# A change to a kernel

A Trainium2 kernel in raw Bass. Each change is traced through the code before it is run; then its result is given, and at the end why.

## The inputs

From the reference program:

~~~python
kernel_name = 'mk_xattn_ffn_d1_seqx_r4_1e1269'
~~~

The reference program's inputs, by name, type and shape:

~~~text
x: float32 [4, 512, 512]
ctx_512: float32 [4, 512, 128]
L0_xattn_W0: float32 [8, 128, 64]
L0_xattn_a_self0: float32 [8, 64]
L0_xattn_a_neigh0: float32 [8, 64]
L0_xattn_b0: float32 [8, 64]
L0_xattn_W1: float32 [8, 512, 64]
L0_xattn_a_self1: float32 [8, 64]
L0_xattn_a_neigh1: float32 [8, 64]
L0_xattn_b1: float32 [8, 64]
L0_ffn_gate_up_proj: float32 [4, 512, 1024]
L0_ffn_down_proj: float32 [4, 512, 512]
~~~

## The kernel

This version passes the check below. Parts that the changes do not touch are left out, as marked.

~~~python
from contextlib import ExitStack
import concourse.bass as bass
from concourse import mybir
F32 = mybir.dt.float32
F32R = mybir.dt.float32r
BF16 = mybir.dt.bfloat16
I32 = mybir.dt.int32
U32 = mybir.dt.uint32
ALU = mybir.AluOpType
ACT = mybir.ActivationFunctionType
AX = mybir.AxisListType
RMAX = bass.bass_isa.ReduceOp.max
RSUM = bass.bass_isa.ReduceOp.add
P = 128
RING = 9
HEXP = 4
YB = 3
WARM = 8
HI, LO = 0, 1
TERMS = ((HI, HI), (HI, LO), (LO, HI))
LN_EPS = 1e-5
MASK = 1e10
ROUNDINGS = 2.0 ** -20
UNDERFLOW = 110.0
GENERAL_SIGNALS = (
# ... lines 26 to 34 left out
    def __init__(self, nc, gen, sems, bank, dram, sizes):
        self.nc, self.t, self.s, self.bank, self.dram = nc, gen, sems, bank, dram
        self.B, self.N, self.D, self.F_IN, self.H, self.FO, self.E, self.KC, self.DI = sizes
        self.loads = (4, self.KC + 3)
    def layer_no(self, b, layer):
        return b * 2 + layer
    def head_no(self, b, layer, h):
        return b * (2 * self.H) + h + layer * self.H
    def unit(self, b, layer, h, e):
        return b * (2 * self.H * self.E) + h * self.E + (layer * self.H * self.E + e)
    def chunk_no(self, b, layer, c):
        return b * (1 + self.KC) + layer + c
# ... lines 47 to 160 left out
            def adj(e):
                return (t["x"][:, e, :].rearrange("p (g r) -> p g r", r=E),
                        t["mask"][:, e, :, :].rearrange("p r g -> p g r"), s["adj"])
# ... lines 164 to 226 left out
            def free():
                dve.wait_ge(s["turned"], 1 + g * KC + B * (1 + KC))
# ... lines 229 to 318 left out
def build(nc, x, ctx, W0, a_self0, a_neigh0, b0, W1, a_self1, a_neigh1, b1, gate_up, down, out,
          ctx_t, W0_t, W1_t, b0_t, b1_t, gate_up_t, down_t):
    B, N, D = x.shape
    F_IN = ctx.shape[2]
    H, _, FO = W0.shape
    E = gate_up.shape[0]
    KC = D // P
    DI = down.shape[1]
# ... lines 327 to 331 left out
    y_table = [nc.dram_tensor(f"y_table{b}", [N, D], F32).ap() for b in range(B)]
    f_table = [nc.dram_tensor(f"f_table{b}", [N, 1], U32).ap() for b in range(B)]
    y_rows = [table.rearrange("(g t) d -> t g d", t=E) for table in y_table]
    f_rows = [table.rearrange("(g e) o -> g (e o)", e=E) for table in f_table]
    with ExitStack() as stack:
        def sem(name):
            return stack.enter_context(nc.semaphore(name))
        def sb_in(where):
            return lambda name, shape, dt=F32: where.enter_context(nc.sbuf_tensor(name, shape, dt))
# ... lines 341 to 346 left out
        ctxT = sb("ctxT", [P, B, N])
        W0_f = sb("W0_f", [P, D])
        after_W0 = sb("after_W0", [P, 5 * D])
        xn = sb("xn", [P, B, D])
# ... lines 351 to 356 left out
        ones = sb("ones", [P, 1])
        b0_col = sb("b0_col", [P, KC])
        b0_neg = sb("b0_neg", [P, KC])
        minus_one = sb("minus_one", [P, 1])
        top8 = sb("top8", [P, B, E, 8])
        found = sb("found", [P, B, E, 8], U32)
        f_row = sb("f_row", [P, B, E], U32)
        ff_row = sb("ff_row", [P, B, E], U32)
        xmv = sb("xmv", [P, B * E, 2])
        x2stat = sb("x2stat", [P, E, B, 6])
        x2mv = sb("x2mv", [P, E, B, 2])
        rstd = sb("rstd", [P, E, B])
        xrstd = sb("xrstd", [P, B * E])
        veps = sb("veps", [P, E, B])
        xveps = sb("xveps", [P, B * E])
        minus_half = sb("minus_half", [P, B * E])
        rowmax = sb("rowmax", [P, 4])
        allmax = sb("allmax", [P, 4])
        rowsum = sb("rowsum", [P, 1 + KC])
        allsum = sb("allsum", [P, 1 + KC])
        colsum = sb("colsum", [P, 1])
        bound = sb("bound", [P, 6])
        gap = sb("gap", [P, B * E])
        lead = sb("lead", [P, B * E])
        sure = sb("sure", [P, B * E])
        sure_n = sb("sure_n", [P, 1])
        flag = sb("flag", [1, 1], I32)
        xstat = x2stat
        hT = acts
        xnT = acts
        W1p = wide
        inner_parts = wide
        sil = hexp
        a_abs = yexp[0:H, 1, 0:4 * FO].rearrange("p (j o) -> p j o", j=4)
        main.close()
        BEFORE_WIDE = B * E * D + 4 * KC * D
        BEFORE_CTX = BEFORE_WIDE + 2 * KC * D + 4 * RING * D
        raw = ExitStack()
        sb = sb_in(raw)
        sb("raw_before", [P, BEFORE_WIDE])
        wide_raw = sb("wide_raw", [P, KC, 2, D])
        ring_raw = sb("ring_raw", [P, RING, 2, 2 * D])
        raw.close()
        first = ExitStack()
        sb = sb_in(first)
        sb("first_before", [P, BEFORE_CTX])
        first_parts = sb("first_parts", [P, 2, KC, 2, P], F32R)
        first_sil = sb("first_sil", [P, 2, D])
        first_xnT = sb("first_xnT", [P, 2, KC, 2, P], F32R)
        first.close()
        gsb = sb_in(stack)
        gen = {
            "x": gsb("gen_x", [P, E, D]),
            "mask": gsb("gen_mask", [P, E, E, P]),
            "ctx": gsb("gen_ctx", [P, E, F_IN]),
            "W": gsb("gen_W", [P, KC, D]),
            "a": gsb("gen_a", [P, 2, D]),
            "bias": gsb("gen_bias", [P, D]),
            "inT": gsb("gen_inT", [P, KC, N]),
            "feat": gsb("gen_feat", [P, E, D]),
            "prod": gsb("gen_prod", [P, D]),
            "score": gsb("gen_score", [P, 2, E, H]),
            "diag": gsb("gen_diag", [P, E, P]),
            "z": gsb("gen_z", [P, N]),
            "leaky": gsb("gen_leaky", [P, N]),
            "logit": gsb("gen_logit", [P, N]),
            "prob": gsb("gen_prob", [P, N]),
            "probT": gsb("gen_probT", [P, E, P]),
            "row": gsb("gen_row", [P, 4]),
            "att": gsb("gen_att", [P, E, D]),
            "exp": gsb("gen_exp", [P, E, D]),
            "ident": gsb("gen_ident", [P, P]),
            "ones": gsb("gen_ones", [P, P]),
            "stat": gsb("gen_stat", [P, E, 6]),
            "mv": gsb("gen_mv", [P, E, 2]),
            "veps": gsb("gen_veps", [P, E]),
            "rstd": gsb("gen_rstd", [P, E]),
            "power": gsb("gen_power", [P, E]),
            "gate_up": gsb("gen_gate_up", [P, KC, D2]),
            "down": gsb("gen_down", [P, KC, D]),
            "xn": gsb("gen_xn", [P, B, D]),
            "silu": gsb("gen_silu", [P, D]),
            "inner": gsb("gen_inner", [P, KC, B * P]),
        }
        bank = [stack.enter_context(nc.psum_tensor(f"bank{i}", [P, 512], F32)) for i in range(8)]
        Z_BANK = (0, 1, 2, 3, 4, 5, 6, 1, 4, 7, 6, 0, 4, 6, 3, 7)
        Y_BANK = (7, 0, 2, 3, 5, 1, 2, 3, 7, 5, 0, 1, 2, 6, 5, 0)
        XN_BANK = (4, 3, 3, 3, 2, 5, 3, 4, 4, 5, 1, 2, 6, 4, 3, 0)
        GATE_BANK = (4, 7, 5, 6, 2, 5, 2, 3, 3, 2, 7, 4, 6, 3, 3, 7)
        UP_BANK = (1, 2, 0, 0, 6, 0, 6, 0, 0, 6, 2, 0, 5, 6, 0, 1)
        IN_BANK = (6, 1, 1, 3)
        DOWN_BANK = (4, 7, 1, 7, 4, 7, 5, 1, 7, 1, 4, 2, 5, 4, 6, 3)
        SURE_BANK = 0
        x_loaded = [sem(f"x_loaded{b}") for b in range(B)]
        ctx_loaded = [sem(f"ctx_loaded{b}") for b in range(B)]
        w_loaded = [sem(f"w_loaded{f}") for f in range(3)]
        b0_loaded = sem("b0_loaded")
        b0_made = sem("b0_made")
        b1_loaded = sem("b1_loaded")
        ring_loaded = [sem(f"ring_loaded{s}") for s in range(RING)]
        y_stored = [sem(f"y_stored{t}") for t in range(E)]
        f_stored = [sem(f"f_stored{b}") for b in range(B)]
        ff_loaded = [[sem(f"ff_loaded{b}_{v}") for v in range(2)] for b in range(B)]
        gathered = [[sem(f"gathered{b}_{v}") for v in range(2)] for b in range(B)]
        again_loaded = sem("again_loaded")
        out_stored = sem("out_stored")
        consts_made = sem("consts_made")
        warm_done = sem("warm_done")
        b1_made = sem("b1_made")
        w_hi = sem("w_hi")
        w_lo = sem("w_lo")
        r_hi = sem("r_hi")
        r_lo = sem("r_lo")
        r_lo_dve = sem("r_lo_dve")
        h_done = sem("h_done")
        h_exp = sem("h_exp")
        h_neg = sem("h_neg")
        h_rest = sem("h_rest")
        h_made = sem("h_made")
        h_hi = sem("h_hi")
        h_lo = sem("h_lo")
        h_lo_pool = sem("h_lo_pool")
        y_seeded = sem("y_seeded")
        y_done = sem("y_done")
        y_exp = sem("y_exp")
        y_made = sem("y_made")
        top_found = sem("top_found")
        row_found = sem("row_found")
        f_made = sem("f_made")
        xstat_made = sem("xstat_made")
        xmv_made = sem("xmv_made")
        x2stat_made = sem("x2stat_made")
        x2mv_made = sem("x2mv_made")
        rstd_made = sem("rstd_made")
        xn_made = sem("xn_made")
        xn_turned = sem("xn_turned")
        xnT_hi = sem("xnT_hi")
        xnT_lo = sem("xnT_lo")
        gate_done = sem("gate_done")
        up_done = sem("up_done")
        silu_made = sem("silu_made")
        in_made = sem("in_made")
        in_hi = sem("in_hi")
        first_in_lo = sem("first_in_lo")
        in_lo = sem("in_lo")
        in_lo_dve = sem("in_lo_dve")
        in_read = sem("in_read")
        in_turned = sem("in_turned")
        down_done = sem("down_done")
        out_made = sem("out_made")
        small_made = sem("small_made")
        all_made = sem("all_made")
        bound_step = sem("bound_step")
        sure_made = sem("sure_made")
        sure_counted = sem("sure_counted")
        flag_made = sem("flag_made")
        W1_v = W1.rearrange("h (c p) o -> p c h o", p=P)
        GU_v = gate_up.rearrange("e (k p) d -> e p k d", p=P)
        DN_v = down.rearrange("e (i p) d -> e p i d", p=P)
        FIRST_KINDS = (("G", 0), ("G", 1), ("G", 2), ("G", 3), ("D", 0), ("D", 1))
        KINDS = (("G", 0), ("G", 1), ("D", 0), ("G", 2), ("G", 3), ("D", 1))
        PER_E = len(KINDS)
        def kind_of(r):
            return (KINDS if r >= PER_E else FIRST_KINDS)[r % PER_E]
        def gu_ring(e, c):
            return PER_E * e + (KINDS if e else FIRST_KINDS).index(("G", c))
        def dn_ring(e, j):
            return PER_E * e + (KINDS if e else FIRST_KINDS).index(("D", j))
        R_LO_DVE = (1, 3, 5, 6, 7, 8, 11, 15, 19, 20, 23)
        H_LO_DVE = (0, 1, 2, 3, 9, 10, 14, 15)
        IN_LO_DVE = (4, 5, 6, 7, 8, 9, 10, 11)
        BELOW_DVE = (0, 2)
        def wait_r_lo(engine, r):
            if r in R_LO_DVE:
                engine.wait_ge(r_lo_dve, R_LO_DVE.index(r) + 1)
            else:
                engine.wait_ge(r_lo, r + 1 - sum(g < r for g in R_LO_DVE))
        def wait_h_lo(engine, n):
            if n in H_LO_DVE:
                engine.wait_ge(h_lo, H_LO_DVE.index(n) + 1)
            else:
                engine.wait_ge(h_lo_pool, n + 1 - sum(g < n for g in H_LO_DVE))
        def wait_in_lo(engine, n):
            if n in IN_LO_DVE:
                engine.wait_ge(in_lo_dve, IN_LO_DVE.index(n) + 1)
            else:
                engine.wait_ge(in_lo, n - KC + 1 - sum(g < n for g in IN_LO_DVE))
        gen_sems = {name: sem("gen_" + name) for name in GENERAL_SIGNALS}
        general = General(nc, gen, gen_sems, bank, dict(
            x=x_rows, ctx=ctx_rows, W0=W0, a_self0=a_self0, a_neigh0=a_neigh0, b0=b0, W1=W1_v, a_self1=a_self1,
            a_neigh1=a_neigh1, b1=b1, gate_up=GU_v, down=DN_v, out=out), (B, N, D, F_IN, H, FO, E, KC, DI))
        def unless_sure(engine, program):
            engine.wait_ge(flag_made, 1)
            n_sure = engine.value_load(flag[0:1, 0:1])
            with engine.If(n_sure < B * N):
                engine.wait_ge(out_stored, 16 * B * E)
                program(engine)
        def unless_sure_hinted(engine, program, mark):
            engine.wait_ge(flag_made, 1)
            n_sure = engine.value_load(flag[0:1, 0:1])
            name = f"general_{nc.next_id()}"
            engine.br_lt(n_sure, B * N, on_true=name + "_run", on_false=name + "_end").branch_hint(mark)
            with nc.body(name + "_run", valid_engines=[engine.engine]):
                engine.wait_ge(out_stored, 16 * B * E)
                program(engine)
                engine.br(name + "_end")
            nc.switch_bb(name + "_end")
        block = stack.enter_context(nc.Block(no_gpsimd_drain=True))
        @block.sync
        def _(sp):
            def load_ctx(b):
                sp.dma_start(ctxT[:, b, :], ctx_t[b]).then_inc(ctx_loaded[b], 16)
            def load_b1(_):
                sp.dma_start(b1_rows[:, :], b1_t).then_inc(b1_loaded, 16)
            def load_w(f):
                sp.dma_start(wide_raw[:, 2 * f - 2:2 * f, LO, :], W1_t[f - 1]).then_inc(w_loaded[f], 16)
            def load_x(b):
                sp.dma_start(x_sb[:, b, :, :], x_rows[b]).then_inc(x_loaded[b], 16)
            def load_r(r):
                if r >= RING:
                    e, (kind, c) = (r - RING) // PER_E, kind_of(r - RING)
                    if kind == "G":
                        sp.wait_ge(up_done, KC * e + (c + 1 if e else KC))
                    elif c == 0 and e:
                        sp.wait_ge(in_read, (KC - 1) * (e - 1) + 2)
                    else:
                        sp.wait_ge(down_done, B * (e + 1))
                kind, c = kind_of(r)
                src = gate_up_t[r // PER_E, c] if kind == "G" else down_t[r // PER_E, c]
                sp.dma_start(ring_raw[:, r % RING, LO, :], src).then_inc(ring_loaded[r % RING], 16)
            def store_y(n):
                sp.wait_ge(y_made, n + 1)
                sp.dma_start(y_rows[n // E][n % E], val[:, n % E, :]).then_inc(y_stored[n % E], 16)
            def store_f(b):
                sp.wait_ge(f_made, E * (b + 1))
                sp.dma_start(f_rows[b], f_row[:, b, :]).then_inc(f_stored[b], 16)
            def store_out(e, b):
                sp.wait_ge(out_made, B * e + b + 1)
                sp.dma_start(out_rows[b, e], x_sb[:, b, e, :]).then_inc(out_stored, 16)
            def again_ctx():
                for t in range(E):
                    sp.wait_ge(y_stored[t], 16 * B)
                sp.dma_start(val[:, :, :].rearrange("p b (t f) -> p b t f", t=E),
                             ctx_rows.rearrange("b g t f -> g b t f")).then_inc(again_loaded, 16)
            def again_w():
                sp.wait_ge(small_made, 1)
                sp.wait_ge(y_made, B * E)
                sp.dma_start(val[:, 0:2, :], W1_t[0]).then_inc(again_loaded, 16)
                sp.dma_start(val[:, 2:4, :], W1_t[1]).then_inc(again_loaded, 16)
                sp.dma_start(yexp[:, 0, :], W0_t).then_inc(again_loaded, 16)
                for j, a in enumerate((a_self0, a_neigh0, a_self1, a_neigh1)):
                    sp.dma_start(a_abs[:, j, :], a).then_inc(again_loaded, 16)
            def again_x(b):
                if b == 0:
                    sp.wait_ge(small_made, 6)
                else:
                    sp.wait_ge(xstat_made, E * b)
                sp.dma_start(val[:, :, :], x_rows[b]).then_inc(again_loaded, 16)
            load_ctx(0)
            load_w(1)
            load_b1(0)
            load_ctx(1)
            load_x(0)
            load_ctx(3)
            load_w(2)
            load_x(1)
            load_r(0)
            load_r(5)
            load_ctx(2)
            load_r(1)
            load_r(4)
            load_r(2)
            load_x(3)
            load_r(3)
            load_x(2)
            store_f(0)
            store_y(0)
            store_y(1)
            store_y(2)
            load_r(7)
            store_y(3)
            store_y(4)
            store_f(1)
            store_y(5)
            store_y(6)
            store_y(7)
            load_r(6)
            store_y(8)
            store_y(9)
            store_f(2)
            store_y(10)
            store_y(11)
            load_r(8)
            store_y(12)
            store_f(3)
            store_y(13)
            store_y(14)
            store_y(15)
            store_out(0, 0)
            again_ctx()
            load_r(9)
# ... lines 658 to 705 left out
            def r_low(r):
                pool.wait_ge(r_hi, r + 1)
                nc.gpsimd.tensor_tensor(ring[:, r % RING, LO, :], ring_raw[:, r % RING, LO, :],
                                        ring[:, r % RING, HI, :].bitcast(F32), ALU.subtract).then_inc(r_lo, 1)
            def h_low(b, c):
                n = KC * b + c
                pool.wait_ge(h_hi, n + 1)
                nc.gpsimd.tensor_tensor(hT[:, b % 2, c, LO, :], hexp[:, n % HEXP, :],
                                        hT[:, b % 2, c, HI, :].bitcast(F32), ALU.subtract).then_inc(h_lo_pool, 1)
            def follow(b, e):
                pool.wait_ge(f_stored[b], 16)
                if e >= 2:
                    pool.wait_ge(ff_loaded[b][e % 2], 16)
                nc.gpsimd.indirect_dma_start(
                    out=ff_row[:, b, e:e + 1], out_offset=None, in_=f_table[b][:, :],
                    in_offset=bass.IndirectOffsetOnAxis(ap=f_row[:, b, e:e + 1], axis=0))\
                    .then_inc(ff_loaded[b][e % 2], 16)
            def gather(b, e):
                for t in range(E):
                    pool.wait_ge(y_stored[t], 16 * (b + 1))
                pool.wait_ge(ff_loaded[b][e % 2], 16 * (e // 2 + 1))
                pool.wait_ge(row_found, E * b + e + 1)
                if e >= 2:
                    pool.wait_ge(x2stat_made, B * (e - 2) + b + 1)
                nc.gpsimd.indirect_dma_start(
                    out=x_sb[:, b, e, :], out_offset=None, in_=y_table[b][:, :],
                    in_offset=bass.IndirectOffsetOnAxis(ap=ff_row[:, b, e:e + 1], axis=0),
                    compute_op=ALU.add).then_inc(gathered[b][e % 2], 16)
            def x2_inverse(e, b):
                last = b + 1 if e == 0 else b + 2
                pool.wait_ge(x2mv_made, 2 * (B * e + last))
                nc.gpsimd.tensor_tensor(rstd[:, e, b:last], veps[:, e, b:last], minus_half[:, b:last], ALU.pow)\
                    .then_inc(rstd_made, 1)
            def inner_low(e, c):
                n = KC * e + c
                pool.wait_ge(in_hi, n + 1)
                nc.gpsimd.tensor_tensor(inner_parts[:, c, LO, :], sil[:, c, :],
                                        inner_parts[:, c, HI, :].bitcast(F32), ALU.subtract).then_inc(in_lo, 1)
            def x_inverse():
                pool.wait_ge(xmv_made, B * E + 1)
                nc.gpsimd.tensor_tensor(xrstd[:, :], xveps[:, :], minus_half[:, :], ALU.pow).then_inc(xmv_made, 1)
            def all_maxima():
                pool.wait_ge(small_made, 6)
                nc.gpsimd.partition_all_reduce(allmax[:, :], rowmax[:, :], P, RMAX).then_inc(all_made, 1)
                nc.gpsimd.partition_all_reduce(allsum[:, :], rowsum[:, :], P, RSUM).then_inc(all_made, 1)
# ... lines 751 to 765 left out
            gather(1, 0)
            h_low(3, 0)
            h_low(3, 1)
            gather(1, 1)
            gather(0, 1)
            follow(2, 0)
            x2_inverse(0, 1)
            follow(2, 1)
            follow(0, 3)
            gather(2, 0)
            gather(0, 2)
            follow(1, 2)
            r_low(4)
            x2_inverse(0, 2)
            follow(3, 0)
            follow(3, 1)
            follow(1, 3)
            gather(3, 0)
            gather(3, 1)
            gather(2, 1)
            x2_inverse(0, 3)
            gather(1, 2)
            follow(2, 2)
            x2_inverse(1, 0)
            follow(2, 3)
            follow(3, 2)
            x2_inverse(1, 2)
            gather(2, 2)
            gather(3, 2)
            x2_inverse(2, 0)
            gather(0, 3)
            gather(2, 3)
            r_low(9)
            x2_inverse(2, 2)
            gather(1, 3)
            follow(3, 3)
            r_low(10)
            gather(3, 3)
            x2_inverse(3, 0)
            r_low(12)
            r_low(13)
            r_low(14)
            r_low(16)
            r_low(17)
            x2_inverse(3, 2)
            r_low(18)
            all_maxima()
            r_low(21)
            r_low(22)
            inner_low(3, 0)
            inner_low(3, 1)
            x_inverse()
            inner_low(3, 2)
            inner_low(3, 3)
            unless_sure(pool, general.gpsimd)
        @block.scalar
        def _(act):
            def w_high(f):
                act.wait_ge(w_loaded[f], 16)
                nc.scalar.mul(W1p[:, 2 * f - 2:2 * f, HI, :], wide_raw[:, 2 * f - 2:2 * f, LO, :], -1.0)\
                    .then_inc(w_hi, 1)
            def r_high(r):
                act.wait_ge(ring_loaded[r % RING], 16 * (r // RING + 1))
                nc.scalar.copy(ring[:, r % RING, HI, :], ring_raw[:, r % RING, LO, :]).then_inc(r_hi, 1)
            def h_exp_of(b, c):
                n = KC * b + c
                act.wait_ge(h_done, n + 1)
                if n >= HEXP:
                    wait_h_lo(act, n - HEXP)
                nc.scalar.activation(hexp[:, n % HEXP, :], bank[Z_BANK[n]][:, :], ACT.Exp, bias=b0_col[:, c:c + 1])\
                    .then_inc(h_exp, 1)
            def h_below(b, c):
                n = KC * b + c
                act.wait_ge(h_exp, n + 1)
                nc.scalar.activation(hexp[:, n % HEXP, :], hexp[:, n % HEXP, :], ACT.Relu, bias=ones[:, 0:1],
                                     scale=-1.0).then_inc(h_rest, 1)
            def h_high(b, c):
                n = KC * b + c
                act.wait_ge(h_made, n + 1)
                if b >= 2:
                    act.wait_ge(y_done, E * (b - 1))
                if n in BELOW_DVE:
                    nc.scalar.mul(hT[:, b % 2, c, HI, :], hexp[:, n % HEXP, :], -1.0).then_inc(h_hi, 1)
                else:
                    nc.scalar.copy(hT[:, b % 2, c, HI, :], hexp[:, n % HEXP, :]).then_inc(h_hi, 1)
            def seed(n):
                if n == 0:
                    act.wait_ge(warm_done, WARM)
                    act.wait_ge(b1_loaded, 16)
                    nc.scalar.activation(b1_rows[:, :], b1_rows[:, :], ACT.Identity, bias=ones[:, 0:1])\
                        .then_inc(b1_made, 1)
                    act.wait_ge(b1_made, 1)
                nc.scalar.copy(bank[Y_BANK[n]][:, :], b1_rows[:, :]).then_inc(y_seeded, 1)
            def y_exp_of(n):
                act.wait_ge(y_done, n + 1)
                if n >= YB:
                    act.wait_ge(y_made, n - YB + 1)
                nc.scalar.activation(yexp[:, n % YB, :], bank[Y_BANK[n]][:, :], ACT.Exp, bias=minus_one[:, 0:1])\
                    .then_inc(y_exp, 1)
            def turned_xn(e, b):
                n = B * e + b
                act.wait_ge(xn_turned, n + 1)
                turned = bank[XN_BANK[n]][:, :].rearrange("p (k g) -> p k g", k=KC)
                if e == 0:
                    if b >= 2:
                        act.wait_ge(up_done, b - 1)
                    nc.scalar.copy(first_xnT[:, b % 2, :, HI, :], turned).then_inc(xnT_hi, 1)
                else:
                    if e == 1:
                        act.wait_ge(y_done, E * (B - 1))
                    if e == 2:
                        act.wait_ge(y_done, E * B)
                    if e == 3:
                        act.wait_ge(up_done, 2 * KC)
                    nc.scalar.copy(xnT[:, (e - 1) % 2, :, HI, b * P:(b + 1) * P], turned).then_inc(xnT_hi, 1)
            def first_silu(b):
                act.wait_ge(gate_done, b + 1)
                if b == 1:
                    act.wait_ge(h_done, KC * B)
                if b >= 2:
                    act.wait_ge(in_turned, b - 1)
                nc.scalar.activation(first_sil[:, 1 - b % 2, :], bank[GATE_BANK[b]][:, :], ACT.Silu)\
                    .then_inc(silu_made, 1)
            def first_inner_high(b):
                act.wait_ge(in_turned, b + 1)
                if b == 0:
                    act.wait_ge(h_done, KC * B)
                if b >= 2:
                    act.wait_ge(down_done, b - 1)
                nc.scalar.copy(first_parts[:, b % 2, :, HI, :],
                               bank[IN_BANK[b]][:, :].rearrange("p (c g) -> p c g", c=KC)).then_inc(in_hi, 1)
            def silu_of(e, c):
                n = KC * e + c
                act.wait_ge(gate_done, n + 1)
                if e > 1:
                    wait_in_lo(act, n - KC)
                elif c == 0:
                    act.wait_ge(h_lo, len(H_LO_DVE))
                    act.wait_ge(h_lo_pool, KC * B - len(H_LO_DVE))
                nc.scalar.activation(sil[:, c, :], bank[GATE_BANK[n]][:, :], ACT.Silu).then_inc(silu_made, 1)
            def inner_high(e, c):
                n = KC * e + c
                act.wait_ge(in_made, n + 1)
                if e == 1:
                    act.wait_ge(y_done, E * B)
                elif c < KC - 1:
                    act.wait_ge(in_read, (KC - 1) * (e - 2) + c + 1)
                else:
                    act.wait_ge(down_done, B * e)
                nc.scalar.copy(inner_parts[:, c, HI, :], sil[:, c, :]).then_inc(in_hi, 1)
            act.dma_start(W0_f[:, :], W0_t).then_inc(w_loaded[0], 16)
            act.dma_start(b0_col[:, :], b0_t).then_inc(b0_loaded, 16)
            act.wait_ge(consts_made, 5)
            nc.scalar.activation(colsum[:, :], ones[:, :], ACT.Exp)
            act.wait_ge(b0_loaded, 16)
            nc.scalar.mul(b0_neg[:, :], b0_col[:, :], -1.0).then_inc(b0_made, 1)
            w_high(1)
            h_exp_of(0, 0)
            h_exp_of(0, 1)
            h_exp_of(0, 2)
            h_below(0, 1)
            h_exp_of(0, 3)
            h_high(0, 0)
            seed(0)
            act.wait_ge(h_made, 1)
            seed(1)
            h_high(0, 1)
            h_below(0, 3)
            act.wait_ge(h_made, 3)
            seed(2)
            w_high(2)
            act.wait_ge(h_made, 4)
            seed(3)
            h_exp_of(1, 0)
            h_high(0, 2)
            h_below(1, 0)
            h_high(0, 3)
            h_exp_of(1, 1)
            h_exp_of(1, 2)
            r_high(0)
            h_below(1, 1)
            y_exp_of(0)
            h_exp_of(1, 3)
            h_below(1, 2)
            h_high(1, 0)
            h_below(1, 3)
            h_high(1, 1)
            act.wait_ge(h_made, 6)
            seed(4)
            y_exp_of(1)
            y_exp_of(2)
            h_high(1, 2)
            act.wait_ge(h_made, 8)
            seed(5)
            h_exp_of(2, 0)
            y_exp_of(3)
            act.wait_ge(y_made, 3)
            seed(6)
            r_high(1)
            h_high(1, 3)
            h_below(2, 0)
            act.wait_ge(y_made, 4)
            seed(7)
            h_exp_of(2, 1)
            r_high(2)
            h_below(2, 1)
            h_exp_of(2, 2)
            y_exp_of(4)
            h_high(2, 0)
            h_below(2, 2)
            h_high(2, 1)
            act.wait_ge(h_made, 10)
            seed(8)
            h_exp_of(2, 3)
            act.wait_ge(y_made, 5)
            seed(9)
            h_below(2, 3)
            h_high(2, 2)
            y_exp_of(5)
            h_high(2, 3)
            act.wait_ge(h_made, 12)
            seed(10)
            y_exp_of(6)
            h_exp_of(3, 0)
            y_exp_of(7)
            h_exp_of(3, 1)
            act.wait_ge(y_made, 6)
            seed(11)
            h_below(3, 0)
            h_below(3, 1)
            act.wait_ge(y_made, 7)
            seed(12)
            y_exp_of(8)
            y_exp_of(9)
            h_high(3, 0)
            h_high(3, 1)
            h_exp_of(3, 2)
            y_exp_of(10)
            act.wait_ge(h_made, 14)
            seed(13)
            r_high(3)
            act.wait_ge(y_made, 10)
            seed(14)
            h_below(3, 2)
            y_exp_of(11)
            turned_xn(0, 0)
            act.wait_ge(y_made, 11)
            seed(15)
            h_exp_of(3, 3)
            r_high(4)
            h_below(3, 3)
            h_high(3, 2)
            r_high(5)
            h_high(3, 3)
            turned_xn(0, 1)
            y_exp_of(12)
            y_exp_of(13)
            y_exp_of(14)
            y_exp_of(15)
            first_silu(0)
            r_high(6)
            turned_xn(0, 2)
            first_inner_high(0)
            first_silu(1)
            r_high(7)
            r_high(8)
            first_silu(2)
            first_inner_high(1)
            turned_xn(0, 3)
            turned_xn(1, 0)
            turned_xn(1, 1)
            turned_xn(1, 2)
            first_inner_high(2)
            turned_xn(1, 3)
            first_silu(3)
            first_inner_high(3)
            r_high(9)
            silu_of(1, 0)
            r_high(10)
            turned_xn(2, 0)
            inner_high(1, 0)
            silu_of(1, 1)
            r_high(11)
            silu_of(1, 2)
            r_high(12)
            inner_high(1, 1)
            turned_xn(2, 1)
            turned_xn(2, 2)
            inner_high(1, 2)
            turned_xn(2, 3)
            silu_of(1, 3)
            inner_high(1, 3)
            r_high(13)
            r_high(14)
            r_high(15)
            turned_xn(3, 0)
            r_high(16)
            silu_of(2, 0)
            r_high(17)
            silu_of(2, 1)
            turned_xn(3, 1)
# ... lines 1067 to 1091 left out
            def w_low(f):
                dve.wait_ge(w_hi, f)
                cols = slice(2 * f - 2, 2 * f)
                nc.vector.scalar_tensor_tensor(W1p[:, cols, LO, :], wide_raw[:, cols, LO, :], -1.0,
                                               W1p[:, cols, HI, :].bitcast(F32), ALU.mult, ALU.subtract)\
                    .then_inc(w_lo, 1)
            def r_low(r):
                dve.wait_ge(r_hi, r + 1)
                nc.vector.tensor_tensor(ring[:, r % RING, LO, :], ring_raw[:, r % RING, LO, :],
                                        ring[:, r % RING, HI, :].bitcast(F32), ALU.subtract).then_inc(r_lo_dve, 1)
            def h_below(b, c):
                n = KC * b + c
                dve.wait_ge(h_exp, n + 1)
                nc.vector.tensor_scalar(hexp[:, n % HEXP, :], hexp[:, n % HEXP, :], 1.0, -1.0, ALU.min, ALU.add)\
                    .then_inc(h_neg, 1)
# ... lines 1107 to 1120 left out
            def h_low(b, c):
                n = KC * b + c
                dve.wait_ge(h_hi, n + 1)
                if n in BELOW_DVE:
                    nc.vector.scalar_tensor_tensor(hT[:, b % 2, c, LO, :], hexp[:, n % HEXP, :], -1.0,
                                                   hT[:, b % 2, c, HI, :].bitcast(F32), ALU.mult, ALU.subtract)\
                        .then_inc(h_lo, 1)
                else:
                    nc.vector.tensor_tensor(hT[:, b % 2, c, LO, :], hexp[:, n % HEXP, :],
                                            hT[:, b % 2, c, HI, :].bitcast(F32), ALU.subtract).then_inc(h_lo, 1)
            def y_value(n):
                dve.wait_ge(y_exp, n + 1)
                if n >= E:
                    dve.wait_ge(y_stored[n % E], 16 * (n // E))
                nc.vector.scalar_tensor_tensor(val[:, n % E, :], yexp[:, n % YB, :], 1.0, bank[Y_BANK[n]][:, :],
                                               ALU.min, ALU.max).then_inc(y_made, 1)
            def find_top(b, e):
                if e == 0:
                    dve.wait_ge(x_loaded[b], 16)
                nc.vector.max(top8[:, b, e, :], x_sb[:, b, e, :]).then_inc(top_found, 1)
            def find_row(b, e):
                dve.wait_ge(top_found, E * b + e + 1)
                nc.vector.max_index(found[:, b, e, :], top8[:, b, e, :], x_sb[:, b, e, :]).then_inc(row_found, 1)
            def rows(b):
                dve.wait_ge(row_found, E * (b + 1))
                for e in range(E):
                    nc.vector.tensor_scalar(f_row[:, b, e:e + 1], found[:, b, e, 0:1], float(N - 1), None,
                                            ALU.min).then_inc(f_made, 1)
            def x2_stats(e, b):
                dve.wait_ge(gathered[b][e % 2], 16 * (e // 2 + 1))
                nc.vector.bn_stats(x2stat[:, e, b, :], x_sb[:, b, e, :]).then_inc(x2stat_made, 1)
            def x2_moments(e, b):
                dve.wait_ge(x2stat_made, B * e + b + 1)
                nc.vector.bn_aggr(x2mv[:, e, b, :], x2stat[:, e, b, :]).then_inc(x2mv_made, 1)
                dve.wait_ge(x2mv_made, 2 * (B * e + b) + 1)
                nc.vector.tensor_scalar(veps[:, e, b:b + 1], x2mv[:, e, b, 1:2], LN_EPS, None, ALU.add)\
                    .then_inc(x2mv_made, 1)
            def normalize(e, b):
                dve.wait_ge(rstd_made, b + 1 if e == 0 else B + 2 * (e - 1) + b // 2 + 1)
                if e > 0:
                    dve.wait_ge(xn_turned, B * (e - 1) + b + 1)
                nc.vector.tensor_scalar(xn[:, b, :], x_sb[:, b, e, :], x2mv[:, e, b, 0:1], rstd[:, e, b:b + 1],
                                        ALU.subtract, ALU.mult).then_inc(xn_made, 1)
            def turned_low(e, b):
                n = B * e + b
                dve.wait_ge(xnT_hi, n + 1)
                turned = bank[XN_BANK[n]][:, :].rearrange("p (k g) -> p k g", k=KC)
                parts = first_xnT[:, b % 2, :, :, :] if e == 0 else xnT[:, (e - 1) % 2, :, :, b * P:(b + 1) * P]
                nc.vector.tensor_tensor(parts[:, :, LO, :], turned, parts[:, :, HI, :].bitcast(F32), ALU.subtract)\
                    .then_inc(xnT_lo, 1)
            def first_inner(b):
                dve.wait_ge(silu_made, b + 1)
                dve.wait_ge(up_done, b + 1)
                nc.vector.tensor_tensor(first_sil[:, 1 - b % 2, :], bank[UP_BANK[b]][:, :], first_sil[:, 1 - b % 2, :],
                                        ALU.mult).then_inc(in_made, 1)
            def first_inner_low(b):
                dve.wait_ge(in_hi, b + 1)
                nc.vector.tensor_tensor(first_parts[:, b % 2, :, LO, :],
                                        bank[IN_BANK[b]][:, :].rearrange("p (c g) -> p c g", c=KC),
                                        first_parts[:, b % 2, :, HI, :].bitcast(F32), ALU.subtract)\
                    .then_inc(first_in_lo, 1)
            def inner(e, c):
                n = KC * e + c
                dve.wait_ge(silu_made, n + 1)
                dve.wait_ge(up_done, n + 1)
                nc.vector.tensor_tensor(sil[:, c, :], bank[UP_BANK[n]][:, :], sil[:, c, :], ALU.mult)\
                    .then_inc(in_made, 1)
            def inner_low(e, c):
                n = KC * e + c
                dve.wait_ge(in_hi, n + 1)
                nc.vector.tensor_tensor(inner_parts[:, c, LO, :], sil[:, c, :],
                                        inner_parts[:, c, HI, :].bitcast(F32), ALU.subtract).then_inc(in_lo_dve, 1)
            def output(e, b):
                n = B * e + b
                dve.wait_ge(down_done, n + 1)
                dve.wait_ge(xn_made, n + 1)
                nc.vector.scalar_tensor_tensor(x_sb[:, b, e, :], x_sb[:, b, e, :], 1.0, bank[DOWN_BANK[n]][:, :],
                                               ALU.subtract, ALU.add).then_inc(out_made, 1)
            def ctx_maximum():
                dve.wait_ge(again_loaded, 16)
                dve.wait_ge(consts_made, 8)
                nc.vector.tensor_reduce(rowmax[:, 0:1], val[:, :, :], AX.XY, ALU.max, apply_absolute_value=True)\
                    .then_inc(small_made, 1)
            def small_maxima():
                dve.wait_ge(again_loaded, 16 * 8)
                nc.vector.tensor_reduce(rowsum[:, 0:1], yexp[:, 0, :], AX.X, ALU.max, apply_absolute_value=True)\
                    .then_inc(small_made, 1)
                nc.vector.tensor_reduce(rowsum[:, 1:1 + KC], val[:, :, :], AX.X, ALU.max, apply_absolute_value=True)\
                    .then_inc(small_made, 1)
                for layer in range(2):
                    nc.vector.tensor_reduce(rowmax[0:H, 1 + layer:2 + layer], a_abs[:, 2 * layer:2 * layer + 2, :],
                                            AX.XY, ALU.add, apply_absolute_value=True).then_inc(small_made, 1)
                nc.vector.tensor_reduce(rowmax[:, 3:4], b0_col[:, :], AX.X, ALU.max,
                                        apply_absolute_value=True).then_inc(small_made, 1)
            def x_stats(b, e):
                dve.wait_ge(again_loaded, 16 * (9 + b))
                if b == 0 and e == 0:
                    dve.wait_ge(x2mv_made, 2 * B * E)
                nc.vector.bn_stats(xstat[:, b, e, :], val[:, e, :]).then_inc(xstat_made, 1)
            def x_moments():
                dve.wait_ge(xstat_made, B * E)
                for t in range(B * E):
                    nc.vector.bn_aggr(xmv[:, t, :], xstat[:, t // E, t % E, :]).then_inc(xmv_made, 1)
                dve.wait_ge(xmv_made, B * E)
                nc.vector.tensor_scalar(xveps[:, :], xmv[:, :, 1], LN_EPS, None, ALU.add).then_inc(xmv_made, 1)
            def check_rows():
                steps = [0]
                def step(ins):
                    steps[0] += 1
                    ins.then_inc(bound_step, 1)
                    dve.wait_ge(bound_step, steps[0])
# ... lines 1232 to 1251 left out
            def count_flag():
                dve.wait_ge(sure_counted, 1)
                nc.vector.tensor_copy(flag[:, :], bank[SURE_BANK][0:1, 0:1]).then_inc(flag_made, 1)
# ... lines 1255 to 1332 left out
            h_low(3, 2)
            find_row(3, 1)
            find_top(3, 2)
            h_low(3, 3)
            find_row(3, 2)
            turned_low(0, 1)
            find_top(3, 3)
            find_row(3, 3)
            y_value(12)
            y_value(13)
            rows(3)
            x2_stats(0, 2)
            y_value(14)
            x2_moments(0, 2)
            first_inner(0)
            y_value(15)
            normalize(0, 2)
            r_low(5)
            r_low(6)
            turned_low(0, 2)
            first_inner_low(0)
            first_inner(1)
            r_low(7)
            x2_stats(0, 3)
            x2_moments(0, 3)
            x2_stats(1, 0)
            x2_stats(1, 1)
            normalize(0, 3)
            first_inner_low(1)
            x2_moments(1, 0)
            x2_stats(1, 2)
            x2_moments(1, 1)
            x2_stats(1, 3)
            x2_moments(1, 2)
            turned_low(0, 3)
            normalize(1, 0)
            normalize(1, 1)
            output(0, 0)
            x2_moments(1, 3)
            x2_stats(2, 0)
            x2_moments(2, 0)
            first_inner(2)
            normalize(1, 2)
            normalize(1, 3)
            x2_stats(2, 1)
            turned_low(1, 0)
            turned_low(1, 1)
            turned_low(1, 2)
            turned_low(1, 3)
            first_inner_low(2)
            x2_moments(2, 1)
            first_inner(3)
            output(0, 1)
            x2_stats(2, 2)
            r_low(8)
            ctx_maximum()
            normalize(2, 0)
            x2_stats(2, 3)
            x2_moments(2, 2)
            inner(1, 0)
            normalize(2, 1)
            first_inner_low(3)
            x2_moments(2, 3)
            output(0, 2)
            x2_stats(3, 0)
            inner(1, 1)
            normalize(2, 2)
            small_maxima()
            x2_moments(3, 0)
            x2_stats(3, 1)
            normalize(2, 3)
            turned_low(2, 0)
            x2_moments(3, 1)
            output(0, 3)
            r_low(11)
            turned_low(2, 1)
            x2_stats(3, 2)
            turned_low(2, 2)
            inner_low(1, 0)
            x2_stats(3, 3)
            inner_low(1, 1)
            x2_moments(3, 2)
            inner(1, 2)
            x2_moments(3, 3)
            inner_low(1, 2)
            inner(1, 3)
            normalize(3, 0)
            inner_low(1, 3)
            turned_low(2, 3)
            normalize(3, 1)
            x_stats(0, 0)
            output(1, 0)
            x_stats(0, 1)
            turned_low(3, 0)
            r_low(15)
            x_stats(0, 2)
            inner(2, 0)
            output(1, 1)
            normalize(3, 2)
            normalize(3, 3)
            x_stats(0, 3)
            turned_low(3, 1)
            inner(2, 1)
            turned_low(3, 2)
            turned_low(3, 3)
            output(1, 2)
            x_stats(1, 0)
            x_stats(1, 1)
            r_low(19)
            inner_low(2, 0)
            output(1, 3)
            x_stats(1, 2)
            x_stats(1, 3)
            inner(2, 2)
            x_stats(2, 0)
            x_stats(2, 1)
            inner_low(2, 1)
            x_stats(2, 2)
            r_low(20)
            inner_low(2, 2)
            x_stats(2, 3)
            inner(2, 3)
            inner_low(2, 3)
            x_stats(3, 0)
            x_stats(3, 1)
            output(2, 0)
            output(2, 1)
            inner(3, 0)
            output(2, 2)
            x_stats(3, 2)
            x_stats(3, 3)
            x_moments()
            inner(3, 1)
            r_low(23)
            inner(3, 2)
            inner(3, 3)
            output(2, 3)
            check_rows()
            output(3, 0)
            output(3, 1)
            output(3, 2)
            output(3, 3)
            count_flag()
            unless_sure_hinted(dve, general.vector, mark)
        @block.tensor
        def _(pe):
            def layer0(b, c):
                n = KC * b + c
                if c == 0:
                    pe.wait_ge(ctx_loaded[b], 16)
                if n == 0:
                    pe.wait_ge(w_loaded[0], 16)
                nc.tensor.matmul(bank[Z_BANK[n]][:, :], W0_f[:, c * P:(c + 1) * P], ctxT[:, b, :],
                                 start=True, stop=True).then_inc(h_done, 1)
            def layer1_part(n, c):
                b, t = n // E, n % E
                if c == 0:
                    pe.wait_ge(y_seeded, n + 1)
                for j, (w, v) in enumerate(TERMS):
                    last = nc.tensor.matmul(bank[Y_BANK[n]][:, :], hT[:, b % 2, c, w, t * P:(t + 1) * P],
                                            W1p[:, c, v, :], start=False, stop=(c == KC - 1 and j == 2),
                                            skip_group_check=True)
                if c == KC - 1:
                    last.then_inc(y_done, 1)
            def layer1(n):
                for c in range(KC):
                    layer1_part(n, c)
            def turn_xn(e, b):
                n = B * e + b
                pe.wait_ge(xn_made, n + 1)
                for k in range(KC):
                    last = nc.tensor.transpose(bank[XN_BANK[n]][:, k * P:(k + 1) * P], xn[:, b, k * P:(k + 1) * P],
                                               ident[:, :])
                last.then_inc(xn_turned, 1)
            def first_half(b, half, done):
                pe.wait_ge(xnT_lo, b + 1)
                if b == 0:
                    for c in range(KC):
                        wait_r_lo(pe, c)
                for k in range(KC):
                    for j, (w, v) in enumerate(TERMS):
                        last = nc.tensor.matmul(bank[(UP_BANK if half else GATE_BANK)[b]][:, :],
                                                first_xnT[:, b % 2, k, w, :],
                                                ring[:, 0:KC, v, (half * KC + k) * P:(half * KC + k + 1) * P],
                                                start=(k == 0 and j == 0), stop=(k == KC - 1 and j == 2))
                last.then_inc(done, 1)
            def first_gate(b):
                first_half(b, 0, gate_done)
            def first_up(b):
                first_half(b, 1, up_done)
            def turn_inner(b):
                pe.wait_ge(in_made, b + 1)
                for c in range(KC):
                    last = nc.tensor.transpose(bank[IN_BANK[b]][:, c * P:(c + 1) * P],
                                               first_sil[:, 1 - b % 2, c * P:(c + 1) * P], ident[:, :])
                last.then_inc(in_turned, 1)
            def first_down(b):
                pe.wait_ge(first_in_lo, b + 1)
                for i in range(KC):
                    r = dn_ring(0, i // 2)
                    if b == 0 and i % 2 == 0:
                        wait_r_lo(pe, r)
                    for j, (w, v) in enumerate(TERMS):
                        last = nc.tensor.matmul(bank[DOWN_BANK[b]][:, :], first_parts[:, b % 2, i, w, :],
                                                ring[:, r % RING, v, (i % 2) * D:(i % 2 + 1) * D],
                                                start=(i == 0 and j == 0), stop=(i == KC - 1 and j == 2))
                last.then_inc(down_done, 1)
            def expert_half(e, c, half, done):
                r = gu_ring(e, c)
                if c == 0:
                    pe.wait_ge(xnT_lo, B * (e + 1))
                wait_r_lo(pe, r)
                for k in range(KC):
                    col = (half * KC + k) * P
                    for j, (w, v) in enumerate(TERMS):
                        last = nc.tensor.matmul(bank[(UP_BANK if half else GATE_BANK)[KC * e + c]][:, :],
                                                ring[:, r % RING, w, col:col + P], xnT[:, (e - 1) % 2, k, v, :],
                                                start=(k == 0 and j == 0), stop=(k == KC - 1 and j == 2))
                last.then_inc(done, 1)
            def gate(e, c):
                expert_half(e, c, 0, gate_done)
            def up(e, c):
                expert_half(e, c, 1, up_done)
            def project_down(e, i, b):
                r = dn_ring(e, i // 2)
                for j, (w, v) in enumerate(TERMS):
                    last = nc.tensor.matmul(bank[DOWN_BANK[B * e + b]][:, :], inner_parts[:, i, w, b * P:(b + 1) * P],
                                            ring[:, r % RING, v, (i % 2) * D:(i % 2 + 1) * D],
                                            start=(i == 0 and j == 0), stop=(i == KC - 1 and j == 2))
                return last
            def down_of(e, i):
                wait_r_lo(pe, dn_ring(e, i // 2))
                wait_in_lo(pe, KC * e + i)
                for b in range(B):
                    last = project_down(e, i, b)
                last.then_inc(in_read, 1)
            def last_down(e, b):
                wait_r_lo(pe, dn_ring(e, 1))
                wait_in_lo(pe, KC * e + KC - 1)
                project_down(e, KC - 1, b).then_inc(down_done, 1)
            def count_sure():
                pe.wait_ge(sure_made, 1)
                nc.tensor.matmul(bank[SURE_BANK][0:1, 0:1], sure_n[:, 0:1], ones[:, 0:1], start=True, stop=True)\
                    .then_inc(sure_counted, 1)
            mark = pe.mark_branch_hint_location()
            pe.wait_ge(consts_made, 3)
            warm = hexp[:, 0, :].bitcast(BF16)
            for k in range(WARM):
                nc.tensor.matmul(bank[k % 8][:, :], ones_bf[:, :], warm[:, 0:512], start=True, stop=True)\
                    .then_inc(warm_done, 1)
            pe.wait_ge(consts_made, 8)
            layer0(0, 0)
            layer0(0, 1)
            layer0(0, 2)
            layer0(0, 3)
            layer0(1, 0)
            layer0(1, 1)
            layer0(1, 2)
            pe.wait_ge(h_made, 2)
            layer0(1, 3)
            pe.wait_ge(w_lo, 1)
            wait_h_lo(pe, 0)
            layer1_part(0, 0)
            layer1_part(1, 0)
            wait_h_lo(pe, 1)
            layer1_part(1, 1)
            layer1_part(0, 1)
            layer1_part(2, 0)
            layer1_part(2, 1)
            layer1_part(3, 0)
            layer1_part(3, 1)
            pe.wait_ge(w_lo, 2)
            wait_h_lo(pe, 2)
            layer1_part(2, 2)
            layer1_part(0, 2)
            wait_h_lo(pe, 3)
            layer1_part(0, 3)
            layer1_part(1, 2)
            layer1_part(1, 3)
            pe.wait_ge(h_made, 5)
            layer0(2, 0)
            layer1_part(3, 2)
            layer1_part(2, 3)
            layer1_part(3, 3)
            pe.wait_ge(y_made, 1)
            layer0(2, 1)
            pe.wait_ge(h_made, 7)
            layer0(2, 2)
            wait_h_lo(pe, 4)
            layer1_part(4, 0)
            wait_h_lo(pe, 5)
            layer1_part(4, 1)
            pe.wait_ge(y_made, 2)
            layer0(2, 3)
            layer1_part(5, 0)
            layer1_part(5, 1)
            wait_h_lo(pe, 6)
            layer1_part(4, 2)
            layer1_part(6, 0)
            layer1_part(6, 1)
            layer1_part(5, 2)
            layer1_part(7, 0)
# ... lines 1635 to 1838 left out
_INS = ['x', 'ctx_512', 'L0_xattn_W0', 'L0_xattn_a_self0', 'L0_xattn_a_neigh0', 'L0_xattn_b0', 'L0_xattn_W1',
        'L0_xattn_a_self1', 'L0_xattn_a_neigh1', 'L0_xattn_b1', 'L0_ffn_gate_up_proj', 'L0_ffn_down_proj']
def _layouts(np, inputs):
# ... lines 1842 to 1844 left out
    B, N, F = ctx.shape
    E, D, _ = gate_up.shape
    C = D // P
    return dict(
        ctx_t=np.ascontiguousarray(ctx.reshape(B, P, N // P, F).transpose(0, 3, 2, 1).reshape(B, F, N)),
        W0_t=np.ascontiguousarray(W0.transpose(1, 0, 2).reshape(F, D)),
        W1_t=np.ascontiguousarray(W1.transpose(1, 0, 2).reshape(2, 2, P, D).transpose(0, 2, 1, 3)),
        b0_t=np.ascontiguousarray(b0.reshape(C, P).T),
# ... lines 1853 to 1856 left out
def kernel(**inputs):
# ... lines 1858 to 1863 left out
    for name in _INS:
        a = _np.ascontiguousarray(inputs[name])
        arrays[f"in_{name}"] = a
        args.append(nc.dram_tensor(f"in_{name}", a.shape, _mybir.dt.from_np(a.dtype), kind="ExternalInput").ap())
    shape = inputs['x'].shape
    args.append(nc.dram_tensor("out_0", shape, _mybir.dt.float32, kind="ExternalOutput").ap())
    host = _layouts(_np, inputs)
    for name, a in host.items():
        arrays[f"in_{name}"] = a
        args.append(nc.dram_tensor(f"in_{name}", a.shape, _mybir.dt.from_np(a.dtype), kind="ExternalInput").ap())
# ... lines 1874 to 1877 left out
~~~

## The check

Each version is built for the chip and then run in the instruction-level simulator with its race detector on. The run must end, and the outputs must be finite and agree with the reference within bounds. A version can fail by a data race, a semaphore race, a deadlock, NaN or inf, wrong values, a read of memory that it has not written, or a refusal by the build. The simulator fills memory that was never written with NaN and refuses most reads of bytes that still belong to an earlier tile.

## Change 1, to the kernel above

~~~diff
--- before.py
+++ after.py
@@ -504,6 +504,7 @@
         in_turned = sem("in_turned")
         down_done = sem("down_done")
         out_made = sem("out_made")
+        w0_first = sem("w0_first")
         small_made = sem("small_made")
         all_made = sem("all_made")
         bound_step = sem("bound_step")
@@ -913,7 +914,8 @@
                 else:
                     act.wait_ge(down_done, B * e)
                 nc.scalar.copy(inner_parts[:, c, HI, :], sil[:, c, :]).then_inc(in_hi, 1)
-            act.dma_start(W0_f[:, :], W0_t).then_inc(w_loaded[0], 16)
+            act.dma_start(W0_f[:, 0:P], W0_t[:, 0:P]).then_inc(w0_first, 16)
+            act.dma_start(W0_f[:, P:D], W0_t[:, P:D]).then_inc(w_loaded[0], 16)
             act.dma_start(b0_col[:, :], b0_t).then_inc(b0_loaded, 16)
             act.wait_ge(consts_made, 5)
             nc.scalar.activation(colsum[:, :], ones[:, :], ACT.Exp)
@@ -1481,6 +1483,8 @@
                 if c == 0:
                     pe.wait_ge(ctx_loaded[b], 16)
                 if n == 0:
+                    pe.wait_ge(w0_first, 16)
+                if n == 1:
                     pe.wait_ge(w_loaded[0], 16)
                 nc.tensor.matmul(bank[Z_BANK[n]][:, :], W0_f[:, c * P:(c + 1) * P], ctxT[:, b, :],
                                  start=True, stop=True).then_inc(h_done, 1)
~~~

### Trace

1. The diff, hunk by hunk.
 - Hunk 1 adds one semaphore, `w0_first`, between `out_made` and `small_made`.
 - Hunk 2 replaces the single `act.dma_start` into `W0_f` by two. Columns 0:P signal `w0_first`; columns P:D signal `w_loaded[0]`. Each adds 16.
 - Hunk 3 makes PE wait for `w0_first` at n == 0 and for `w_loaded[0]` at n == 1, both inside `layer0`.

2. Semaphore budget. The printed list, with B = E = 4 and RING = 9, comes to: loads 4+4+3+3, ring 9, y_stored 4, f_stored 4, ff_loaded 8, gathered 8, and single names after those, for 99 in all; with `w0_first` 100. GENERAL_SIGNALS is left out, but its text spans about nine lines, so the budget likely holds.

3. Shapes. `W0_f` is [128, D] with D = KC·P = 512. `W0_t` is `reshape(F, D)`, that is [128, 512]. The slices `[:, 0:P]` are [128, 128] on both sides, and `[:, P:D]` are [128, 384] on both. Together they cover columns 0..511 exactly once, with no overlap. The last dimension stays contiguous: 512 B and 1536 B per row. The dtype is F32 on both sides, so no cast is asked of the ACT queue. Both are legal HWDGE copies, with 128 partitions outermost.

4. Semaphore counts. `w0_first` receives one +16 and is awaited at 16. `w_loaded[0]` still receives exactly one +16, from the second DMA, because `load_w` is called only with f = 1 and 2, which use `w_loaded[1]` and `w_loaded[2]`. Can an engine completion of one half fill the count of the other? No: the halves have separate semaphores, and the Trainium skill's DMA page says that the full 16 on a DMA's own semaphore means its data landed. Order between the two DMAs is not needed either.

5. First reads on PE.
 - `layer0(0, 0)`: n = 0, waits for `ctx_loaded[0]` and `w0_first` ≥ 16, reads columns 0:128. Covered by the first half.
 - `layer0(0, 1)`: n = 1, waits for `w_loaded[0]` ≥ 16, reads 128:256. Covered by the second.
 - `layer0(0, 2)` and `(0, 3)`: read 256:384 and 384:512, with no new wait, but PE has already passed the wait of n = 1.
 - Middle trip `layer0(2, 0)`: n = 8, c = 0, columns 0:128, long after both waits. `layer0(2, 1)` likewise for 128:256.
 - Last trip c = 3, b = 3: the call itself is in the left-out part of `tensor`. Whatever its place there, the printed prologue has already passed both waits.
 Does any call reach c ≥ 1 before n = 1? The printed sequence begins (0,0), (0,1), (0,2), (0,3), so none does.

6. Is the `if n == 1` nested under `if n == 0`? It stands at the same indentation, and the old wait line falls under it. It does run for n = 1.

7. Reuse of the bytes of `W0_f`. `first_before` ends at BEFORE_CTX. From there `first_parts` takes 2·4·2·128 = 2048 words, equal to `ctxT` (4·512). `first_sil` takes 1024 words: its index 0 falls on the 512 words of `W0_f`, its index 1 on `after_W0`. The first writer of index 0 is `first_silu(1)`, since 1 − 1 % 2 = 0. It carries `act.wait_ge(h_done, KC * B)`, that is 16 matmuls done. Each DMA half was awaited by PE before a matmul counted there, so both writes and all reads are ordered before that write. `first_silu(0)` writes index 1, outside `W0_f`.

8. Could ordering of the first half get lost, as `w_loaded[0]` no longer covers it? Its chain is `w0_first` → PE → matmul n = 0 → `h_done`. This meets every overwriter that relies on `h_done`. The `gen` buffers are written only after `out_stored` reaches 16·B·E, which lies downstream of `h_done` too.

9. Neighbours on ACT. The next DMA is `b0_col` with its own `b0_loaded`; the compute that follows waits for `consts_made` and `b0_loaded`, neither changed. No ACT wait precedes either new DMA, so both issue at once and PE cannot hang on them. `again_w` reads the whole of `W0_t` from DRAM, which nobody writes. `General` is handed `W0`, not `W0_t` or `W0_f`.

10. Values. Each matmul sees the same weights and ctx columns, with the same `start=True, stop=True` and the same `Z_BANK` entries. `h_done` counting is unchanged. Left-out lines of `vector`, `gpsimd`, `scalar` and `sync` are not judged.

11. Weighing. No place above led to a failure. The riskiest new access is the PE read of columns 128:512, which the moved wait at n == 1 closes ahead of n = 1, 2 and 3; the overwrite by `first_silu(1)` is closed by `wait_ge(h_done, KC * B)`. The forecast is that the version should pass.

Verdict before the run: it passes the check (chance of passing: 96 in 100).

### Result

The version passed the check.

## Why change 1 passed

A near version failed with a semaphore race:

~~~text
SemaphoreRace: PE (I-2543) waits for semaphore $108 w_loaded0 >= 16, which can be met by Activation (I-690) (incremented it to 16) and also by Activation (I-691) (incremented it to 32): on hardware the wait may pass after either.
~~~

From that version to this one:

~~~diff
--- before.py
+++ after.py
@@ -505,4 +505,5 @@
         down_done = sem("down_done")
         out_made = sem("out_made")
+        w0_first = sem("w0_first")
         small_made = sem("small_made")
         all_made = sem("all_made")
@@ -914,5 +915,5 @@
                     act.wait_ge(down_done, B * e)
                 nc.scalar.copy(inner_parts[:, c, HI, :], sil[:, c, :]).then_inc(in_hi, 1)
-            act.dma_start(W0_f[:, 0:P], W0_t[:, 0:P]).then_inc(w_loaded[0], 16)
+            act.dma_start(W0_f[:, 0:P], W0_t[:, 0:P]).then_inc(w0_first, 16)
             act.dma_start(W0_f[:, P:D], W0_t[:, P:D]).then_inc(w_loaded[0], 16)
             act.dma_start(b0_col[:, :], b0_t).then_inc(b0_loaded, 16)
@@ -1482,6 +1483,8 @@
                 if c == 0:
                     pe.wait_ge(ctx_loaded[b], 16)
-                if n < 2:
-                    pe.wait_ge(w_loaded[0], 16 * (n + 1))
+                if n == 0:
+                    pe.wait_ge(w0_first, 16)
+                if n == 1:
+                    pe.wait_ge(w_loaded[0], 16)
                 nc.tensor.matmul(bank[Z_BANK[n]][:, :], W0_f[:, c * P:(c + 1) * P], ctxT[:, b, :],
                                  start=True, stop=True).then_inc(h_done, 1)
~~~

The riskiest place is PE's first read, `W0_f[:, 0:P]` in `layer0(0, 0)`, because two DMAs from one ACT queue now fill `W0_f`. It holds because the first adds 16 to `w0_first` alone and PE runs `pe.wait_ge(w0_first, 16)` at n == 0. The second adds 16 to `w_loaded[0]` alone, awaited at n == 1, before any read of columns 128:512.

The near version put both on `w_loaded[0]`, and PE waited for `16 * (n + 1)`. The message names PE (I-2543) waiting for `w_loaded0 >= 16`, which Activation (I-690) or (I-691) can meet. The only printed increments of `w_loaded[0]` in the near version are the two `W0_f` DMAs. The differing lines are the first DMA's semaphore, its declaration and PE's waits.

The rule comes from the message (a wait must not be satisfiable by different unordered increments) and from the Trainium skill's "DMA: Bandwidth & Descriptors": completion is not FIFO per issuing engine, and two in-flight DMAs on one semaphore can fill 16 with a mix of engine completions. By that page, a matmul in the near version could read stale columns on a chip (not run).

Later reuse of `W0_f` by `first_silu(1)` stays behind `act.wait_ge(h_done, KC * B)`.

The trace in hindsight. The forecast was right. Steps 4 and 5 decided it: one +16 per semaphore, and each wait ahead of the first read of its columns. Recounted: 99 semaphores became 100 without the `General` ones; first slice 128 columns and second 384, making 512; rows of 512 B and 1536 B; `first_parts` 2048 words, `first_sil` 1024. Step 2 guessed the size of GENERAL_SIGNALS from its left-out lines; the completed build settles that doubt. Step 7's placement of `ctxT` at BEFORE_CTX rests on left-out allocations, though the `h_done` wait orders that reuse anyway. Step 5 said openly that the call for b = 3, c = 3 is not printed.

To carry over. When one DMA is split so that a consumer can start on the first piece, check that each piece in flight that is awaited on its own has its own semaphore and that each wait stands before the first read of that piece's columns; issue order on one queue does not make a shared count safe.
